# A change to a kernel

A Trainium2 kernel in raw Bass. Each change is traced through the code before it is run; then its result is given, and at the end why.

## The inputs

From the reference program:

~~~python
kernel_name = 'mk_decoder_preln_d1_seqx_r2_e878f8'
~~~

The reference program's inputs, by name, type and shape:

~~~text
x: float32 [16, 224, 512]
ctx_768: float32 [16, 750, 384]
mask_BxS2_bf1: bool [16, 750]
L0_attn_W_in: float32 [3072, 512]
L0_attn_b_in: float32 [3072]
L0_attn_W_out: float32 [512, 1024]
L0_attn_b_out: float32 [512]
L0_xattn_Wq: float32 [512, 512]
L0_xattn_Wk: float32 [384, 512]
L0_xattn_Wv: float32 [384, 512]
L0_xattn_Wo: float32 [512, 512]
L0_ffn_router_w: float32 [8, 512]
L0_ffn_wg: float32 [8, 512, 2048]
L0_ffn_wu: float32 [8, 512, 2048]
L0_ffn_wd: float32 [8, 2048, 512]
~~~

## The kernel

This version passes the check below. Parts that the changes do not touch are left out, as marked.

~~~python
import concourse.bass as bass
from concourse import mybir
from contextlib import ExitStack
import numpy as np
F32 = mybir.dt.float32
F32R = mybir.dt.float32r
I32 = mybir.dt.int32
U32 = mybir.dt.uint32
ALU = mybir.AluOpType
ACT = mybir.ActivationFunctionType
AX = mybir.AxisListType
B, T, D = 16, 224, 512
N = B * T
P = 128
HT = T // 2
# ... lines 16 to 32 left out
class Opening:
    def __init__(self, c, nc):
# ... lines 35 to 41 left out
        self.wq = [place(f"wq{i}", i * KQ, [P, KD, D], F32R) for i in range(2)]
# ... lines 43 to 63 left out
        self.ident = c.enter_context(nc.sbuf_tensor("ident", [P, P], F32))
        def sem(name):
            return c.enter_context(nc.semaphore(name))
# ... lines 67 to 71 left out
def self_attention(nc, x, ctx, cmask, w_in, b_in, w_out, b_out, w_q, w_k, w_v, router_w, cst, x1, x1n, obias, op):
    with ExitStack() as outer:
        def sb(stack, name, shape, dt=F32):
            return stack.enter_context(nc.sbuf_tensor(name, shape, dt))
        def sem(name):
            return outer.enter_context(nc.semaphore(name))
# ... lines 78 to 121 left out
        with ExitStack() as c:
# ... lines 123 to 142 left out
            with nc.Block() as block:
                @block.sync
                def _(sp):
# ... lines 146 to 159 left out
                def _(pe):
# ... lines 161 to 178 left out
                def _(act):
# ... lines 180 to 183 left out
                def _(dve):
# ... lines 185 to 206 left out
        with ExitStack() as c:
# ... lines 208 to 222 left out
            psS = [c.enter_context(nc.psum_tensor(f"psS{i}", [P, 512], F32)) for i in range(2)]
# ... lines 224 to 245 left out
            with nc.Block() as block:
                @block.sync
                def _(sp):
# ... lines 249 to 305 left out
                def _(pe):
# ... lines 307 to 331 left out
                    def scores(t, par):
# ... lines 333 to 336 left out
                        for h in range(2):
                            n, q, to = HT * (h + 1), slice(h * HT, h * HT + HT), h * HT
                            for a, b_ in ((hi, hi), (hi, lo), (lo, hi)):
                                for hd in range(2):
                                    rows = slice(hd * SD, hd * SD + SD)
                                    m = pe.matmul(psS[hd][0:HT, to:to + n], a[rows, 0, q], b_[rows, 1, 0:n],
# ... lines 343 to 436 left out
                def _(act):
# ... lines 438 to 494 left out
                    def high_w(i):
                        act.wait_ge(op.w_loaded[i], 16)
                        act.activation((op.wq, op.wk, op.wv)[i][0][:], op.raws[i][:], ACT.Copy).then_inc(op.w_hi, 1)
# ... lines 498 to 503 left out
                def _(pool):
# ... lines 505 to 528 left out
                def _(dve):
# ... lines 530 to 551 left out
                    def mask_max(t, par):
# ... lines 553 to 556 left out
                        for hd in range(2):
                            for h in range(2):
                                n, to = HT * (h + 1), h * HT
                                m = dve.tensor_tensor_reduce(pr[par][:, hd, to:to + n], psS[hd][0:HT, to:to + n], mask[:, h, 0:n],
# ... lines 561 to 603 left out
                    def low_w(i):
                        hi, lo = (op.wq, op.wk, op.wv)[i]
# ... lines 606 to 639 left out
UNITS = ("K10 V04 M1_0 K11 Q2 V05 Q3 M0_0 X0 X1 "
         "K20 V10 M1_1 K21 V11 V12 V13 N0 M0_1 N1 O0 L "
         "K30 M1_2 O1 K31 V14 V15 C00 C10 Q0 C20 M0_2 C01 Q1 C11 "
         "K00 C21 V00 M1_3 K01 V01 V02 V03 M0_3").split()
# ... lines 644 to 647 left out
U_LAST = U_LAST + "M1_4 N0_14 N1_14 L_14 N0_15 N1_15 L_15".split()
# ... lines 649 to 651 left out
        self.bank = at % BANKS
        self.n = at + b * per_batch
        self.before = at // BANKS + b * (per_batch // BANKS)
        self.after = self.before + 1
# ... lines 656 to 680 left out
def cross_attention(nc, x1, x1n, ctx, cmask, w_o, router_w, cst, x2, rows_w, logits, op):
    with ExitStack() as outer:
        def sb(stack, name, shape, dt=F32):
            return stack.enter_context(nc.sbuf_tensor(name, shape, dt))
        def sem(name):
            return outer.enter_context(nc.semaphore(name))
        wq, wk, wv, wo, ident, rw = op.wq, op.wk, op.wv, op.wo, op.ident, op.rw
        rwT = sb(outer, "rwT", [P, KD, E])
        with ExitStack() as c:
# ... lines 690 to 708 left out
            psS = c.enter_context(nc.psum_tensor("x_psS", [P, 2, 512], F32))
# ... lines 710 to 745 left out
            with nc.Block() as block:
                @block.sync
                def _(sp):
# ... lines 749 to 839 left out
                def _(pool):
# ... lines 841 to 885 left out
                def _(pe):
                    def bank(u):
                        if not (isinstance(u.before, int) and u.before == 0):
                            pe.wait_ge(pj_free[u.bank], u.before)
                        return pj[u.bank]
# ... lines 891 to 904 left out
                    def project_q(u, i, *x_units):
# ... lines 906 to 908 left out
                        for k in range(KD):
                            m = mm3(pe, o[:, 0:T], (wq[0][:, k, cols], wq[1][:, k, cols]), (xT[0][:, k, :], xT[1][:, k, :]),
# ... lines 911 to 927 left out
                        pe.wait_ge(y_ready, 4 * b + 4)
                        o = bank(u)
                        for k in range(KD):
                            m = pe.matmul(o[0:HT, :], yT[:, k, h * HT:(h + 1) * HT], wo[:, k, :], start=(k == 0), stop=(k == KD - 1))
                        m.then_inc(pj_full, 1)
                    def turn_rows(u, b, h, wait=True):
                        if wait:
                            pe.wait_ge(xr_ready, 2 * b + h + 1)
                        o = bank(u)
                        for k in range(KD):
                            m = pe.transpose(o[:, k * HT:(k + 1) * HT], xr[:, h, k * P:(k + 1) * P], ident[0:HT, 0:HT])
                        m.then_inc(pj_full, 1)
                    def route(u, *n_units):
                        for x in n_units:
                            done(x)
                        o = bank(u)
                        for h in range(2):
                            for k in range(KD):
                                m = pe.matmul(o[0:HT, h * E:(h + 1) * E], xrT[h][:, k, :], rwT[:, k, :], start=(k == 0), stop=(k == KD - 1))
                        m.then_inc(pj_full, 1)
                    def turn_max(u, t, i):
                        pe.wait_ge(s_taken, 8 * t + 4 * i + 4)
                        o = bank(u)
                        for n in range(4):
                            m = pe.transpose(o[:, n * HT:(n + 1) * HT], mx[:, 2 * i + n // 2, n % 2:n % 2 + 1].to_broadcast((HT, P)),
                                             ident[0:HT, 0:HT])
                        m.then_inc(pj_full, 1)
                    def scores(t, g, j, h):
                        n, head = 8 * t + 2 * j + h, 4 * g + j
                        if not below(n, 1):
                            pe.wait_ge(s_taken, n)
                        for s in range(2):
                            m = pe.matmul(psS[0:HT, s, 0:376], q_st[0:97, head, h * HT:(h + 1) * HT],
                                          k_st[4 * (g % 2) + j][0:97, SHALF[s]], start=True, stop=True)
                        m.then_inc(s_full, 1)
                    def shifted(t, g, j, units):
                        for i in units:
                            n = 12 * t + 3 * j + i
                            if not below(n, 2):
                                pe.wait_ge(exp_done, n - 1)
                            for s in range(2):
                                r = 2 * i + s
                                m = pe.matmul(psE[(j + i) % 2][0:KR, s * T:(s + 1) * T],
                                              k_st[4 * (g % 2) + j][0:99, r * KR:(r + 1) * KR],
                                              q_st[0:99, 4 * g + j, :], start=True, stop=True)
                            m.then_inc(st_full, 1)
                    def values(t, g):
                        pe.wait_ge(exp_done, 12 * t + 12)
                        if not below(t, 1):
                            pe.wait_ge(y_ready, t)
                        for r in range(KB):
                            for j in range(4):
                                head = 4 * g + j
                                m = pe.matmul(psY[32 * j:32 * j + 32, 0:T], v[:, r, head * XD:(head + 1) * XD],
                                              pt[j][:, r // 2, (r % 2) * T:(r % 2 + 1) * T], start=(r == 0), stop=(r == KB - 1))
                        m.then_inc(y_full, 1)
                    def totals(t, g):
                        if isinstance(t, int) and t == 4 * B - 1:
                            pe.wait_ge(pt_summed, 4 * t + 3)
                            pe.wait_ge(last_sum, 1)
                        else:
                            pe.wait_ge(pt_summed, 4 * t + 4)
                        for j in range(4):
                            m = pe.matmul(psZ[32 * j:32 * j + 32, 0:T], ones[:], ptsum[4 * (g % 2) + j][:], start=True, stop=True)
                        m.then_inc(z_full, 1)
                    pe.wait_ge(op.rw_loaded, 16)
                    for k in range(KD):
                        m = pe.transpose(psYZ[:, k * E:(k + 1) * E], rw[:, k * P:(k + 1) * P], ident[0:E, 0:E])
                    m.then_inc(rw_turned, 1)
                    for h in range(2):
                        turn_x(unit_of(-1, f"X{h}"), 0, h)
                    for s in range(2):
                        for k in range(CD):
                            turn_ctx(unit_of(-1, f"C{k}{s}"), 0, k, s)
                    project_q(unit_of(-1, "Q0"), 0, unit_of(-1, "X0"), unit_of(-1, "X1"))
                    project_q(unit_of(-1, "Q1"), 1)
                    project_k(unit_of(-1, "K00"), 0, 0, unit_of(-1, "C00"), unit_of(-1, "C10"))
                    project_k(unit_of(-1, "K01"), 0, 1, unit_of(-1, "C11"))
                    for r in range(4):
                        project_v(unit_of(-1, f"V0{r}"), 0, r)
                    pe.wait_ge(rw_out, 1)
                    pe.wait_ge(zeroed, 1)
                    pe.wait_ge(wo_loaded, 16)
                    def body(b, first, last):
                        t = 4 * b
# ... lines 1013 to 1020 stand in the diff
                                if g == 0:
                                    project_v(U("V05"), 0, 5)
                                elif g == 1:
                                    project_v(U("V12"), 1, 2)
                                elif g == 2 and not last:
                                    turn_ctx(U("C00"), b + 1, 0, 0)
                                    turn_ctx(U("C10"), b + 1, 1, 0)
                                elif g == 3 and not last:
                                    project_v(U("V02"), 0, 2)
                            elif j == 3:
                                turn_max(U(f"M0_{g}"), n, 0)
                                if g == 0 and not last:
                                    turn_x(U("X0"), b + 1, 0)
                                elif g == 1 and old:
                                    turn_rows(U("N1"), b - 2, 1)
                                elif g == 2 and not last:
# ... lines 1037 to 1042 stand in the diff
                                elif g == 1:
                                    project_v(U("V10"), 1, 0)
                                elif g == 3 and not last:
                                    turn_ctx(U("C21"), b + 1, 2, 1)
                                    project_v(U("V00"), 0, 0)
                                if prev:
                                    turn_max(U(f"M1_{g}"), n - 1, 1)
                                if g == 2 and not first:
                                    project_out(U("O1"), b - 1, 1)
                            elif j == 1:
                                if pprev:
                                    totals(n - 2, g)
                                if g == 0:
                                    project_q(U("Q2"), 2)
                                elif g == 1:
                                    project_v(U("V11"), 1, 1)
                                elif g == 2:
                                    project_v(U("V14"), 1, 4)
                                    project_v(U("V15"), 1, 5)
                                elif not last:
                                    project_v(U("V01"), 0, 1)
                            elif j == 2:
                                if g == 0:
                                    project_q(U("Q3"), 3)
                                elif g == 1:
                                    project_v(U("V13"), 1, 3)
                                    if old:
                                        turn_rows(U("N0"), b - 2, 0)
                                elif g == 2 and not last:
                                    project_q(U("Q0"), 0, U("X0"))
                                    turn_ctx(U("C20"), b + 1, 2, 0)
                                elif g == 3 and not last:
                                    project_v(U("V03"), 0, 3)
                            else:
                                if g == 0 and not last:
                                    turn_x(U("X1"), b + 1, 1)
                                elif g == 1:
                                    if not first:
                                        project_out(U("O0"), b - 1, 0)
                                    if old:
                                        route(U("L"), U("N0"), U("N1"))
                                elif g == 2 and not last:
                                    project_q(U("Q1"), 1)
                                    turn_ctx(U("C11"), b + 1, 1, 1)
                        for g in range(4):
                            n, prev, gp = t + g, not (first and g == 0), (g + 3) % 4
                            if g % 2 == 0:
                                pe.wait_ge(q_placed[g // 2], 192 * b + 192)
                            for j in range(4):
                                pe.wait_ge(k_placed[j], placed(b, g))
                                scores(n, g, j, 0)
                                if prev:
                                    if j == 0:
                                        done(U(f"M0_{gp}") if g else unit_of(b - 1, "M0_3"))
                                    elif j == 2:
                                        done(U(f"M1_{g}"))
                                    shifted(n - 1, gp, j, (0, 1))
                                first_gap(g, j)
                                if prev:
                                    shifted(n - 1, gp, j, (2,))
                                scores(n, g, j, 1)
                                second_gap(g, j)
                            if prev:
                                if g == 1:
                                    done(U("V05"))
                                elif g == 3:
                                    done(U("V15"))
                                values(n - 1, gp)
                    all_batches(pe, body)
                    def last_project(h, k):
                        m = pe.matmul(psS[0:HT, h, :], yT[:, k, h * HT:(h + 1) * HT], wo[:, k, :], start=(k == 0), stop=(k == KD - 1))
                        if k == KD - 1:
                            m.then_inc(last_out, 1)
                    n, last = 4 * B, lambda name: unit_of(B - 1, name)
                    done(last("M0_3"))
                    shifted(n - 1, 3, 0, range(3))
                    turn_max(last("M1_4"), n - 1, 1)
                    totals(n - 2, 2)
                    turn_rows(last("N0_14"), B - 2, 0)
                    shifted(n - 1, 3, 1, range(3))
                    turn_rows(last("N1_14"), B - 2, 1)
                    done(last("M1_4"))
                    shifted(n - 1, 3, 2, range(3))
                    last_project(0, 0)
                    shifted(n - 1, 3, 3, range(3))
                    for h, k in ((1, 0), (0, 1), (1, 1)):
                        last_project(h, k)
                    values(n - 1, 3)
                    totals(n - 1, 3)
                    for h in range(2):
                        last_project(h, 2)
                    pe.wait_ge(y_ready, n)
                    for h in range(2):
                        last_project(h, 3)
                    route(*(last(f"{x}_14") for x in ("L", "N0", "N1")))
                    turn_rows(last("N0_15"), B - 1, 0)
                    pe.wait_ge(last_norm, 1)
                    turn_rows(last("N1_15"), B - 1, 1, False)
                    route(*(last(f"{x}_15") for x in ("L", "N0", "N1")))
                @block.scalar
                def _(act):
                    def full(u):
                        act.wait_ge(pj_full, u.n + 1)
                        return pj[u.bank]
                    def high_x(u, h):
                        o = full(u)
                        act.activation(xT[0][:, :, h * HT:(h + 1) * HT], o[:, 0:4 * HT].rearrange("p (k t) -> p k t", k=KD),
                                       ACT.Copy).then_inc(hi_done, 1)
                    def high_ctx(u, k, s):
                        o = full(u)
                        act.activation(cT[0][:, k, s * HALF:(s + 1) * HALF], o[:, 0:HALF], ACT.Copy).then_inc(hi_done, 1)
                    def high_q(u, b, i):
                        if i == 0:
                            act.wait_ge(valid_done, b + 1)
                        if i in (0, 2) and not below(b, 1):
                            act.wait_ge(q_placed[i // 2], 192 * b)
                        o = full(u)
                        act.activation(qT[0][:, i, :], o[:, 0:T], ACT.Copy, scale=valid[:, 0:1]).then_inc(hi_done, 1)
                    def high_k(u, b, g, s):
                        if s == 0 and not below(4 * b + g, 2):
                            for j in range(4):
                                act.wait_ge(k_placed[j], placed(b, g - 2) if g > 1 else placed(b - 1, g + 2))
                        o, cols = full(u), KHALF[s]
                        act.activation(kT[g % 2][0][:, cols], o[:, 0:cols.stop - cols.start], ACT.Copy).then_inc(hi_done, 1)
                    def out_v(u, half, r):
                        o = full(u)
                        act.activation(v[:, r, half * 256:half * 256 + 256], o[0:KR, 0:256], ACT.Copy).then_inc(pj_free[u.bank], 1)
                    def high_max(u, g, i):
                        o = full(u)
                        act.activation(q_st[96:99, 4 * g + 2 * i:4 * g + 2 * i + 2, :],
                                       o[96:99, 0:2 * T].rearrange("p (j t) -> p j t", j=2), ACT.Identity,
                                       bias=ident[96:99, 96:97], scale=ident[96:99, 98:99]).then_inc(m_high, 1)
                    def mask(b, i):
                        if i == 0:
                            if not below(b, 1):
                                for j in range(4):
                                    act.wait_ge(k_placed[j], placed(b - 1, 1))
                            act.wait_ge(m_loaded, 16 * b + 16)
                            act.activation(mk[:], mk8[:], ACT.Copy).then_inc(mask_step, 1)
                        elif i == 1:
                            act.wait_ge(valid_done, b + 1)
                            act.wait_ge(mask_step, 3 * b + 1)
                            act.activation(mk[96:97, :], mk[96:97, :], ACT.Copy, scale=BIG, bias=-BIG).then_inc(mask_step, 1)
                        else:
                            act.wait_ge(mask_step, 3 * b + 2)
                            act.activation(mk[96:97, :], mk[96:97, :], ACT.Copy, scale=valid[96:97, :]).then_inc(mask_step, 1)
                    def normalise(b, halves=range(2)):
                        if isinstance(b, int) and b == B - 1:
                            act.wait_ge(rln, RLN_STEPS * B + 20)
                        else:
                            act.wait_ge(newton, NEWTON_STEPS * b + NEWTON_STEPS)
                        if not below(b, 1):
                            act.wait_ge(xr_stored, 16 * b)
                        for h in halves:
                            act.activation(xr[:, h, :], xres[:, h, :], ACT.Identity, bias=lnw[:, 6 + h:7 + h],
                                           scale=lnw[:, 2 + h:3 + h]).then_inc(xr_ready, 1)
                    def out_rows(u, h):
# ... lines 1200 to 1233 left out
                        def U(name):
                            return unit_of(b, name)
# ... lines 1236 to 1320 left out
                    high_max(unit_of(B - 1, "M1_4"), 3, 1)
# ... lines 1322 to 1330 left out
                def _(dve):
# ... lines 1332 to 1358 left out
                    def maximum(t, j, h):
                        dve.wait_ge(s_full, 8 * t + 2 * j + h + 1)
                        dve.tensor_reduce(mx[:, j, h:h + 1], psS[0:HT, :, 0:376], AX.XY, ALU.max).then_inc(s_taken, 1)
# ... lines 1362 to 1413 left out
                        def U(name):
                            return unit_of(b, name)
# ... lines 1416 to 1504 left out
                    low_max(unit_of(B - 1, "M1_4"), 2 * n, 3, 1)
# ... lines 1506 to 1511 left out
                    for h in range(2):
                        dve.wait_ge(last_out, h + 1)
                        dve.tensor_tensor(xres[:, h, :], psS[0:HT, h, :], xres[:, h, :], ALU.add).then_inc(last_added, 1)
# ... lines 1515 to 1557 left out
def experts(nc, out, w_g, w_u, w_d, cst, rows_w, logits):
    with ExitStack() as c:
        def sb(name, shape, dt=F32):
            return c.enter_context(nc.sbuf_tensor(name, shape, dt))
        def sem(name):
            return c.enter_context(nc.semaphore(name))
        def psum(name):
            return c.enter_context(nc.psum_tensor(name, [P, 512], F32))
# ... lines 1566 to 1603 left out
        S = {n: sem("e_" + n) for n in names}
# ... lines 1605 to 1626 left out
        with nc.Block() as block:
            @block.sync
            def _(sp):
# ... lines 1630 to 1673 left out
            def _(pool):
# ... lines 1675 to 1690 left out
                def expert(e, last):
# ... lines 1692 to 1712 left out
                    for t in range(SLOT_TILES):
                        hold(pool, S["gate"], S["y_out"], SLOT_TILES * e + t + 1)
                        rows, _, cols, end = rows_now(t)
# ... lines 1716 to 1724 left out
            def _(pe):
# ... lines 1726 to 1843 left out
            def _(act):
# ... lines 1845 to 1906 left out
            def _(dve):
# ... lines 1908 to 2126 left out
~~~

## The check

Each version is built for the chip and then run in the instruction-level simulator with its race detector on. The run must end, and the outputs must be finite and agree with the reference within bounds. A version can fail by a data race, a semaphore race, a deadlock, NaN or inf, wrong values, a read of memory that it has not written, or a refusal by the build. The simulator fills memory that was never written with NaN and refuses most reads of bytes that still belong to an earlier tile. The race detector takes semaphore waits and drains, with what follows from them, as order. Queue order serves between TensorE's matmuls and transposes, except in the row-tile case below; on another engine it does not order a compute instruction's write after an earlier compute instruction's read, whatever the distance. It also counts as data races, when nothing orders them, two engines on one PSUM bank and 32-partition quadrant, reads included; two matmuls from different row tiles of one tiling mode into one bank and quadrant; and two Pool instructions in which different Q7 cores both read or both write the same 16 partitions, the cores being counted from each operand's start partition. A wait on an engine's compute instruction covers its earlier compute instructions. Most reads of SBUF or PSUM bytes last written under another tensor's name are refused, padding included.

## Change 1, to the kernel above

~~~diff
--- before.py
+++ after.py
@@ -1013,8 +1013,13 @@
                         old = not below(b, 2)
                         def U(name):
                             return unit_of(b, name)
+                        def throwaway(n):
+                            for _ in range(n):
+                                pe.matmul(psS[0:HT, 1, 384:512], wq[0][:, 0, 0:HT], wq[0][:, 1, 0:P], start=True, stop=True)
                         def first_gap(g, j):
                             n, nxt, ng = t + g, not (last and g == 3), (g + 1) % 4
+                            if last and g >= 2 and not (g == 2 and j < 2):
+                                throwaway(6 if j < 3 else 3)
                             if j < 2 and nxt:
                                 project_k(U(f"K{ng}{j}"), ng, j, *([U("C21" if j else "C20")] if g == 3 else []))
                             elif j == 2:
@@ -1037,6 +1042,8 @@
                                     turn_ctx(U("C01"), b + 1, 0, 1)
                         def second_gap(g, j):
                             n, prev, pprev = t + g, not (first and g == 0), not (first and g < 2)
+                            if last and (g == 3 or g == 2 and j > 1):
+                                throwaway(6 if j < 3 else 4)
                             if j == 0:
                                 if g == 0:
                                     project_v(U("V04"), 0, 4)
~~~

### Trace

1. The diff, hunk by hunk.
 - Hunk 1a adds `throwaway(n)`: n matmuls into `psS[0:HT, 1, 384:512]`, stationary `wq[0][:, 0, 0:HT]`, moving `wq[0][:, 1, 0:P]`, with no wait and no increment.
 - Hunk 1b calls it at the head of `first_gap` under `last and g >= 2 and not (g == 2 and j < 2)`, 6 times (3 at j = 3).
 - Hunk 2 calls it at the head of `second_gap` under `last and (g == 3 or g == 2 and j > 1)`, 6 times (4 at j = 3).
 - No semaphore count, pool or unit index changes.

2. Operand legality. `psS` is `[P, 2, 512]` F32, 4 KiB per partition, two banks; index 1 is one 2 KiB bank. Columns 384:512 are 128 fp32 inside it. The output has 112 partitions, matching the stationary operand's `0:HT` = 112 columns; K is 128 on both sides. Both operands are F32R from `op.wq`, "`[P, KD, D], F32R`", the tensor that `project_q` uses as `wq[0]`. The shapes agree and the output fits one bank, so no refusal follows from these lines.

3. Are the operand bytes written? `project_q(U("Q2"), 2)` at g = 0 of the same batch reads `wq[0][:, k, cols]` for every k, and the high part comes from `high_w`: "`act.activation((op.wq, op.wk, op.wv)[i][0][:], ...)`", which covers the whole tensor. Whether anything reuses that space late in the last batch lies in omitted lines. It stays open and is not needed below.

4. Do the results corrupt values? `scores` writes columns 0:376 and `maximum` reads `psS[0:HT, :, 0:376]`. Columns 384:512 are disjoint from both. Each matmul is `start=True, stop=True`; the Trainium skill's PSUM page says `first_mm` clears the bits of the bank, not the data. No open accumulation group stands in that bank during the loop: each score is also start and stop. `last_project` starts after `body` with `start=(k == 0)`. Values survive by address.

5. Do the banks conflict? Trace g = 2, j = 2 of the last batch, b = 15, t = 60, n = 62. `scores(62, 2, 2, 1)` has score number 8·62 + 4 + 1 = 501. It waits `s_taken >= 501`, meaning maxima 0 to 500 are done, then writes both banks and does `m.then_inc(s_full, 1)`, bringing `s_full` to 502. The next line of the loop is `second_gap(2, 2)`, whose first act is `throwaway(6)`. No wait stands between that increment and the six writes to bank 1.

6. The other side is `maximum(62, 2, 1)`: "`dve.wait_ge(s_full, 8 * t + 2 * j + h + 1)`" is 496 + 4 + 1 + 1 = 502, met by the scores matmul itself. It then reads `psS[0:HT, :, 0:376]`, bank 1 included, partitions 0 to 111, and raises `s_taken` to 502. Is the throwaway ordered before this read? The awaited increment sits on an earlier PE instruction, so no. Is it ordered after? That needs PE to have waited for `s_taken >= 502` or something later on VectorE; the last such wait was 501. Neither direction holds.

7. Do disjoint columns save it? The PSUM page says accesses of two engines to one bank and quadrant collide even at disjoint columns, and the check counts this. Partitions 0:112 on both sides share all four quadrants. The suspicion is confirmed as a conflict.

8. The `first_gap` calls. At g = 2, j = 3 the score is 502; after `scores(62, 2, 3, 0)` PE meets only `shifted(61, 1, 3, (0, 1))`, waiting `exp_done >= 12*61 + 9 + i - 1`, 740 and 741, concerning tile 61. That shows no wait on the maximum of score 502. At j = 2 `done(U("M1_2"))` intervenes; its body is omitted, so that one call might be covered. The `second_gap` calls have no such line.

9. Deadlock? The throwaways neither wait nor increment, so `s_full`, `s_taken` and `pj_full` counts stand. PE queue order covers the next `scores`, on the same operands' row tile. No hang follows.

10. Weighing. The finding is steps 5 to 7: PE writes `psS` bank 1 while VectorE's `maximum` reads that bank, unordered on every schedule, for each `second_gap` call from g = 2, j = 2 of the last batch. Values and counts would otherwise hold. The forecast is a data race by PSUM bank conflict.

Verdict before the run: it fails with a data race (chance of passing: 3 in 100).

### Result

The version failed with a data race.

~~~text
PsumBankConflict: PSUM bank conflict (core 0): DVE READ(x_psS) and the earlier PE WRITE(x_psS) both use PSUM bank 4, partitions 0-31, and nothing orders them: the earlier instruction is PE instruction #16809 and engine DVE is only synchronized with PE instructions through #16799.
Prior Instruction I-9043 :  PE Matmult out=[dt.float32@x_psS_set+896:[[1024, 112], [1, 128]]] in=[dt.float32r@wq0_51_set+512:[[2048, 128], [1, 128]], dt.float32r@wq0_51_set:[[2048, 128], [1, 112]]] start_tensor_calc=True stop_tensor_calc=True tile_size=(128, 128) tile_position=(0, 0) 
Current Instruction I-11419 : DVE TensorReduce wait:S[x_s_full]>=501 out=[dt.float32@x_mx_set+4:[[8, 112], [1, 1]]] in=[dt.float32@x_psS_set:[[1024, 112], [512, 2], [1, 376]]] op=AluOpType.max axis=AxisListType.XY  update:S[x_s_taken]++1
~~~

## Trying a fix

Steps 5 to 7 found the conflict; it fires one score earlier, at the `first_gap(2, 2)` call step 8 left possibly covered. `S[x_s_full]>=501` is `maximum(62, 2, 0)`, reading I-9043's bank; DVE knows PE through #16799, not #16809. Throwaways need `s_taken` first, where PE already waits.

~~~diff
--- before.py
+++ after.py
@@ -1014,11 +1014,10 @@
                         def U(name):
                             return unit_of(b, name)
-                        def throwaway(n):
-                            for _ in range(n):
+                        def throwaway(count, taken):
+                            pe.wait_ge(s_taken, taken)
+                            for _ in range(count):
                                 pe.matmul(psS[0:HT, 1, 384:512], wq[0][:, 0, 0:HT], wq[0][:, 1, 0:P], start=True, stop=True)
                         def first_gap(g, j):
                             n, nxt, ng = t + g, not (last and g == 3), (g + 1) % 4
-                            if last and g >= 2 and not (g == 2 and j < 2):
-                                throwaway(6 if j < 3 else 3)
                             if j < 2 and nxt:
                                 project_k(U(f"K{ng}{j}"), ng, j, *([U("C21" if j else "C20")] if g == 3 else []))
@@ -1043,6 +1042,4 @@
                         def second_gap(g, j):
                             n, prev, pprev = t + g, not (first and g == 0), not (first and g < 2)
-                            if last and (g == 3 or g == 2 and j > 1):
-                                throwaway(6 if j < 3 else 4)
                             if j == 0:
                                 if g == 0:
@@ -1108,6 +1105,11 @@
                                 if prev:
                                     shifted(n - 1, gp, j, (2,))
+                                fill = last and (g == 3 or g == 2 and j > 1)
+                                if fill:
+                                    throwaway(6 if j < 3 else 3, 8 * n + 2 * j + 1)
                                 scores(n, g, j, 1)
                                 second_gap(g, j)
+                                if fill:
+                                    throwaway(6 if j < 3 else 4, 8 * n + 2 * j + 2)
                             if prev:
                                 if g == 1:
~~~

Each throwaway group now follows the maximum of the latest score, and the next read of `psS` waits for a later PE increment. Between two scores the new wait repeats the one the next `scores` makes, so no hang follows there. At j = 3 the second wait precedes `values`, a small deadlock risk if VectorE wanted `y_full` first. A reuse of `wq` bytes in left-out lines remains possible. Passing is likely. Chance of passing: 88 in 100.

The patched version passed the check.

The pass confirms the `s_taken` waits and no hang at j = 3; the separate hunks were not run alone, and the patched version was not run on a chip. The patch cures the fault and keeps all throwaway calls and counts. It gives up their overlap with `maximum` and moves them behind each gap's own work. After `second_gap` at j = 3 the new wait also holds back `values`.

## Why change 1 failed

Before the change, `pe.wait_ge(s_taken, n)` in `scores` stood before the loop's `psS` writes; the reported throwaway wrote bank 1 between scores 500 and 501, ahead of that wait. The PSUM page measured TensorE writes against VectorE reads on one bank and quadrant as `PSUM_COLLISION` with mostly wrong read data, so a chip would be harmed where the two overlap (this kernel not run there).

The trace in hindsight. The forecast was right, by the real mechanism. Steps 5 to 7 decided it, and their recounts hold: score 501, `s_full` 502.

The pair traced, `second_gap(2, 2)` against `maximum(62, 2, 1)`, is a sibling of the one reported, which lies one score earlier. Step 8 left that earlier call open behind `done(U("M1_2"))`; the result settles that this line does not order the throwaways after the maximum of score 500. Step 3's doubt about reuse of `wq` rested on left-out lines; the patched version still reads `wq[0]` and passes.

To carry over. When matmuls are added to a PSUM bank, check that every access of another engine to that bank and quadrant, read or write, is ordered before or after them, even if the columns are unused and the results are discarded.
